# A change to a kernel

A Trainium2 kernel in Tile. Each change is traced through the code before it is run; then its result is given, and at the end why.

## The inputs

From the reference program:

~~~python
kernel_name = 'mk_prb_d1_jaxref_r4_4aa810'
~~~

The reference program's inputs, by name, type and shape:

~~~text
L0_attn_hidden_states: float32 [4, 1024, 512]
L0_attn_Wq: float32 [512, 2048]
L0_attn_bq: float32 [2048]
L0_attn_Wcmp: float32 [512, 1]
L0_attn_bcmp: float32 [1]
L0_attn_Wk: float32 [512, 128]
L0_attn_bk: float32 [128]
L0_attn_Wv: float32 [512, 128]
L0_attn_bv: float32 [128]
L0_attn_Wlk: float32 [512, 2048]
L0_attn_blk: float32 [2048]
L0_attn_Wlv: float32 [512, 2048]
L0_attn_blv: float32 [2048]
L0_attn_qn_w: float32 [128]
L0_attn_kn_w: float32 [128]
L0_attn_Wo: float32 [2048, 512]
L0_attn_bo: float32 [512]
L0_ffn_input2: float32 [512, 512]
L0_ffn_scale: float32 []
L0_ffn_scale1: float32 []
~~~

## The kernel

This version passes the check below.

~~~python
import math
from contextlib import ExitStack
import numpy as np
import concourse.bass as bass
import concourse.tile as tile
from concourse import mybir
from concourse.bass import ds, ts
from concourse.masks import make_identity
from concourse._compat import with_exitstack
F32 = mybir.dt.float32
BF16 = mybir.dt.bfloat16
U32 = mybir.dt.uint32
AF = mybir.ActivationFunctionType
ALU = mybir.AluOpType
AX = mybir.AxisListType
P = 128
D = 128
RATIO = 4
ROPE = 64
HALF = ROPE // 2
BLK = 32
NB = P // BLK
EPS_LN = 1e-5
EPS_RMS = 1e-6
NEG = -1e30
TAKEN = 3e38
TAKEN_FROM = 1e38
FP8_MIN_NORMAL = 2.0**-6
FP8_OVERFLOW = 1.1 * 2.0**119
@with_exitstack
def kernel_body(
    ctx: ExitStack,
    tc: tile.TileContext,
    hidden: bass.AP,
    Wq: bass.AP,
    bq: bass.AP,
    Wcmp: bass.AP,
    bcmp: bass.AP,
    Wk: bass.AP,
    bk: bass.AP,
    Wv: bass.AP,
    bv: bass.AP,
    Wlk: bass.AP,
    blk: bass.AP,
    Wlv: bass.AP,
    blv: bass.AP,
    qn_w: bass.AP,
    kn_w: bass.AP,
    Wo: bass.AP,
    bo: bass.AP,
    input2: bass.AP,
    scale: bass.AP,
    scale1: bass.AP,
    rope: bass.AP,
    rows: bass.AP,
    out: bass.AP,
):
    nc = tc.nc
    B, S, HID = hidden.shape
    NH = Wq.shape[1] // D
    KK = HID // P
    NCH = S // P
    NU = NH // 2
    NE = P // RATIO
    NT = B * NCH
    NN = NT * NU
    assert S // RATIO <= 2 * P and NU == 8 and HID == 512
    const = ctx.enter_context(tc.tile_pool(name="const", bufs=1))
    work = ctx.enter_context(tc.tile_pool(name="work", bufs=2))
    dram = ctx.enter_context(tc.tile_pool(name="dram", bufs=2, space=bass.MemoryType.DRAM))
    psum = ctx.enter_context(tc.tile_pool(name="psum", bufs=2, space=bass.MemoryType.PSUM))
    def blocks(v):
        return v.rearrange("p (b i) -> p b i", i=BLK)
    def scratch(name, shape=(P, 512), dtype=F32):
        return work.tile(list(shape), dtype, tag="scratch", name=name, bufs=2)
    def pp(name):
        return psum.tile([P, 512], F32, tag="pp", name=name, bufs=2)
    ctx.enter_context(tc.manual_schedule())
    x_tiles, angles = {}, {}
    def load_x(t, purpose):
        b, c = divmod(t, NCH)
        xt = work.tile([P, HID], F32, tag="x", name=f"x_{purpose}_{t}")
        nc.sync.dma_start(xt, hidden[b, ts(c, P), :])
        x_tiles[purpose, t] = xt
    def load_angles(t):
        c = t % NCH
        cs = work.tile([P, ROPE], F32, tag="cs", name=f"cs_{t}")
        nc.sync.dma_start(cs, rope[ts(c, P), :])
        cse = work.tile([NE, ROPE], F32, tag="cse", name=f"cse_{t}")
        nc.sync.dma_start(
            cse, rope.rearrange("(n r) f -> n r f", r=RATIO)[ts(c, NE), RATIO - 1, :]
        )
        angles[t] = (cs, cse)
    wqk_sb = [const.tile([P, KK, 512], F32, name=f"wqk_{u}") for u in range(NU)]
    wlv_sb = [const.tile([P, KK, 256], F32, name=f"wlv_{u}") for u in range(NU)]
    wo_sb = [const.tile([P, 2, HID], F32, name=f"wo_{u}") for u in range(NU)]
    def load_wqk(u, engine):
        for i, w in enumerate((Wq, Wlk)):
            engine.dma_start(
                wqk_sb[u][:, :, ts(i, 256)], w[:, ts(u, 256)].rearrange("(k p) n -> p k n", p=P)
            )
    def load_wlv(u, engine):
        engine.dma_start(wlv_sb[u], Wlv[:, ts(u, 256)].rearrange("(k p) n -> p k n", p=P))
    def load_wo(u, engine):
        engine.dma_start(wo_sb[u], Wo[ts(u, 256), :].rearrange("(h p) n -> p h n", p=P))
    wkv_sb = const.tile([P, KK, 2 * D + 1], F32, name="wkv_sb")
    bias_f = work.tile([P, 1024], F32, tag="probT", name="bias_f", bufs=1)[0:BLK, 0:512]
    bkv_sb = const.tile([NE, 2 * D], F32, name="bkv_sb")
    norm_w = const.tile([P, 2, D], F32, name="norm_w")
    bcmp_sb = const.tile([P, 1], F32, name="bcmp_sb")
    scales = const.tile([P, 2], F32, name="scales")
    blv_n = work.tile([P, 2, P], F32, tag="cT", name="blv_n", bufs=1)[0:NH, 0, :]
    load_x(0, "norm")
    nc.vector.memset(bias_f, 0.0)
    nc.scalar.dma_start(bias_f[0:NU, 0:256], bq.rearrange("(u n) -> u n", u=NU))
    nc.scalar.dma_start(bias_f[0:NU, 256:512], blk.rearrange("(u n) -> u n", u=NU))
    load_wqk(0, nc.sync)
    with nc.allow_non_contiguous_dma(reason="512 words once"):
        nc.scalar.dma_start(
            wkv_sb[:, :, 2 * D : 2 * D + 1], Wcmp.rearrange("(k p) o -> p k o", p=P)
        )
    nc.sync.dma_start(wkv_sb[:, :, 0:D], Wk.rearrange("(k p) n -> p k n", p=P))
    nc.sync.dma_start(wkv_sb[:, :, D : 2 * D], Wv.rearrange("(k p) n -> p k n", p=P))
    nc.scalar.dma_start(norm_w[:, 0, :], qn_w.partition_broadcast(P))
    nc.scalar.dma_start(norm_w[:, 1, :], kn_w.partition_broadcast(P))
    nc.scalar.dma_start(bcmp_sb, bcmp.partition_broadcast(P))
    load_wqk(1, nc.sync)
    load_angles(0)
    nc.scalar.dma_start(bkv_sb[:, 0:D], bk.partition_broadcast(NE))
    nc.scalar.dma_start(bkv_sb[:, D : 2 * D], bv.partition_broadcast(NE))
    load_x(1, "norm")
    load_wqk(2, nc.sync)
    load_wlv(0, nc.sync)
    load_wlv(1, nc.sync)
    load_wlv(2, nc.sync)
    load_angles(1)
    def late_loads():
        nc.scalar.dma_start(blv_n, blv.rearrange("(h d) -> h d", h=NH))
        nc.scalar.dma_start(scales[:, 0:1], scale.partition_broadcast(P))
        nc.scalar.dma_start(scales[:, 1:2], scale1.partition_broadcast(P))
    bias_b = const.tile([P, 512], BF16, name="bias_b")
    nc.vector.memset(bias_b, 0.0)
    nhalf = const.tile([P, 4], F32, name="nhalf")
    nc.vector.memset(nhalf, -0.5)
    logits = const.tile([P, BLK], F32, name="logits")
    nc.vector.memset(logits, 0.0)
    picks = const.tile([P, NE], F32, name="picks")
    ident = const.tile([P, P], F32, name="ident")
    make_identity(nc, ident)
    inv = const.tile([P, 1], F32, name="inv")
    sel = const.tile([P, NU], BF16, name="sel")
    mask_b = const.tile([P, 2 * P + NE], BF16, name="mask_b")
    bo_sb = const.tile([P, HID], F32, name="bo_sb")
    blvT = const.tile([P, NH], F32, name="blvT")
    def small_constants():
        nc.vector.tensor_scalar(
            norm_w[:, 0, :], norm_w[:, 0, :], 1.0 / math.sqrt(D), None, ALU.mult
        )
        part = work.tile([P, 1024], F32, tag="probB", name="part", bufs=1).bitcast(BF16)
        part = part[0:BLK, 0:512]
        nc.vector.tensor_copy(bias_b[0:BLK, :], bias_f)
        nc.vector.tensor_tensor(bias_f, bias_f, bias_b[0:BLK, :], ALU.subtract)
        nc.vector.tensor_copy(part, bias_f)
        nc.vector.tensor_copy(bias_b[BLK : 2 * BLK, :], part)
        nc.vector.tensor_tensor(bias_f, bias_f, part, ALU.subtract)
        nc.vector.tensor_copy(bias_b[2 * BLK : 3 * BLK, :], bias_f)
        nc.vector.tensor_tensor(
            sel, ident[:, 0:NU], ident[:, BLK : BLK + NU], ALU.add
        )
        nc.vector.tensor_tensor(
            sel, sel, ident[:, 2 * BLK : 2 * BLK + NU], ALU.add
        )
    def pick_tokens():
        nc.gpsimd.memset(picks, 1.0)
        for base, step, mult in ((0, -RATIO, 1), (RATIO - 1, RATIO, -1)):
            nc.gpsimd.affine_select(
                out=picks,
                in_=picks,
                compare_op=ALU.is_ge,
                fill=0.0,
                base=base,
                pattern=[[step, NE]],
                channel_multiplier=mult,
            )
    def masks():
        mask_f = scratch("mask_f")
        nc.gpsimd.memset(mask_f[:, 0 : 2 * P + NE], 0.0)
        for cols, step, base, mult in (
            (ds(0, P), 1, 0, -1),
            (ds(P, P), -1, 0, 1),
            (ds(2 * P, NE), -RATIO, 1 - RATIO, 1),
        ):
            n = NE if step == -RATIO else P
            nc.gpsimd.affine_select(
                out=mask_f[:, cols],
                in_=mask_f[:, cols],
                compare_op=ALU.is_ge,
                fill=NEG,
                base=base,
                pattern=[[step, n]],
                channel_multiplier=mult,
            )
        nc.vector.tensor_copy(mask_b, mask_f[:, 0 : 2 * P + NE])
    def late_constants():
        nc.scalar.dma_start(bo_sb, bo.partition_broadcast(P))
        nc.vector.tensor_tensor(inv, scales[:, 0:1], scales[:, 1:2], ALU.mult)
        nc.vector.reciprocal(inv, inv)
        bp = pp("blvT_ps")
        nc.tensor.transpose(bp[:, 0:NH], blv_n, ident[:NH, :NH])
        nc.scalar.activation(blvT, bp[:, 0:NH], AF.Copy, scale=0.5)
    first_row = {}
    def load_first_row(u):
        row = work.tile([P, 1024], F32, tag="probB", name=f"first_row_{u}", bufs=1)[:, 0:512]
        for i, w in enumerate((Wq, Wlk)):
            nc.sync.dma_start(row[:, ts(i, 256)], w[0, ts(u, 256)].partition_broadcast(P))
        first_row[u] = row
    def fold_first_row(u):
        w = wqk_sb[u]
        nc.vector.tensor_tensor(
            w, w, first_row.pop(u).unsqueeze(1).to_broadcast([P, KK, 512]), ALU.subtract
        )
        for i, bias in enumerate((bq, blk)):
            nc.sync.dma_start(
                w[0:1, 0, ts(i, 256)], bias[ts(u, 256)].partition_broadcast(1)
            )
    def quantize(dst, src, scalar, tag, m=None):
        v = scratch(f"qv_{tag}") if tag[0] == "x" else src
        if m is None:
            m = scratch(f"qm_{tag}")
        nc.vector.tensor_scalar(v, src, scalar, None, ALU.mult)
        nc.vector.tensor_scalar(
            m.bitcast(U32), v.bitcast(U32), 0x7F800000, None, ALU.bitwise_and
        )
        nc.vector.tensor_scalar(m, m, FP8_MIN_NORMAL, 1.5 * 2.0**20, ALU.max, ALU.mult)
        nc.gpsimd.tensor_tensor(v, v, m, ALU.add)
        yield
        nc.gpsimd.tensor_tensor(v, v, m, ALU.subtract)
        yield
        nc.gpsimd.tensor_scalar(m, v, FP8_OVERFLOW, 0.0, ALU.mult, ALU.mult)
        yield
        nc.gpsimd.tensor_tensor(dst, v, m, ALU.add)
        yield
    w2_sb = const.tile([P, KK, HID], BF16, name="w2_sb")
    w2_raw = [wo_sb[NU // 2 + k][:, 0, :] for k in range(KK)]
    def round_w2():
        for k in range(KK):
            spare = wo_sb[NU // 2 + k][:, 1, :]
            yield from quantize(w2_sb[:, k, :], w2_raw[k], scales[:, 1:2], f"w2_{k}", spare)
    def rstd_of(ss, n, mul, eps, name):
        r = work.tile([P, 4], F32, tag="rstd", name=name, bufs=4)
        r = r[: ss.shape[0], 0:n]
        nc.gpsimd.tensor_scalar(r, ss, mul, eps, ALU.mult, ALU.add)
        nc.gpsimd.tensor_tensor(r, r, nhalf[: ss.shape[0], 0:n], ALU.pow)
        return r
    def square_sum(acc, src, name):
        junk = work.tile([P, D], BF16, tag="junk", name=f"junk_{name}", bufs=1)
        nc.scalar.activation(junk[: src.shape[0]], src, AF.Square, accum_out=acc)
    def rotate(th, cs, nh, a, name):
        p = th.shape[0]
        a = a.rearrange("p (h t f) -> p h t f", h=nh, t=2)
        bb = work.tile([p, nh, 2, HALF], F32, tag=f"ropeb{nh}", name=f"rb_{name}", bufs=1)
        x12 = th[:, :, 0:ROPE].rearrange("p h (t f) -> p h t f", t=2)
        def wide(v):
            return v.unsqueeze(1).unsqueeze(1).to_broadcast([p, nh, 2, HALF])
        nc.gpsimd.tensor_tensor(bb, x12, wide(cs[:, HALF:ROPE]), ALU.mult)
        yield
        nc.vector.tensor_tensor(a, x12, wide(cs[:, 0:HALF]), ALU.mult)
        yield
        nc.vector.tensor_tensor(x12[:, :, 0, :], a[:, :, 0, :], bb[:, :, 1, :], ALU.subtract)
        nc.vector.tensor_tensor(x12[:, :, 1, :], a[:, :, 1, :], bb[:, :, 0, :], ALU.add)
    entries = {}
    chunks = {}
    def chunk_prep(t):
        b, c = divmod(t, NCH)
        xt = x_tiles.pop(("norm", t))
        if c == 0:
            entries[b] = (
                work.tile([P, 2 * P], F32, tag="ckT", name=f"ckT_{b}"),
                work.tile([P, 2, D], F32, tag="cv", name=f"cv_{b}"),
            )
        ckT, cv = entries[b]
        st = work.tile([P, 8], F32, tag="lnst", name=f"lnst_{t}")
        nc.vector.bn_stats(st[:, 0:6], xt)
        nc.vector.bn_aggr(st[:, 6:8], st[:, 0:6])
        r = rstd_of(st[:, 7:8], 1, 1.0, EPS_LN, f"lnr_{t}")
        yield "A0"
        if c == 0:
            nc.gpsimd.memset(cv, 0.0)
        yield "B0"
        xn = None
        if t:
            off = work.tile([P, 2], F32, tag="off", name=f"off_{t}")
            nc.gpsimd.tensor_scalar(off[:, 0:1], st[:, 6:7], -1.0, None, ALU.mult)
            nc.scalar.activation(
                xt, xt, AF.Identity, bias=off[:, 0:1], scale=1.0, accum_out=off[:, 1:2]
            )
            nc.gpsimd.tensor_scalar(off[:, 1:2], off[:, 1:2], 1.0 / HID, None, ALU.mult)
        else:
            xn = scratch(f"xn_{t}")
            nc.vector.tensor_scalar(xn, xt, st[:, 6:7], r, ALU.subtract, ALU.mult)
        yield "A1"
        if t:
            xn = scratch(f"xn_{t}")
            nc.vector.tensor_scalar(xn, xt, off[:, 1:2], r, ALU.subtract, ALU.mult)
        yield "B1"
        xp = pp(f"xp_{t}")
        for k in range(KK):
            nc.tensor.transpose(xp[:, ts(k, P)], xn[:, ts(k, P)], ident)
        yield "A2"
        xnT = work.tile([P, KK + 1, P], F32, tag="xnT", name=f"xnT_{t}")
        nc.scalar.copy(xnT[:, 0:KK, :].rearrange("p k s -> p (k s)"), xp)
        if t:
            nc.scalar.copy(xnT[:, KK, :], xp[:, 0:P])
            nc.vector.memset(xnT[0:1, KK, :], 1.0)
        chunks[t] = xnT
        yield "B2"
        yp = pp(f"yp_{t}")
        for k in range(KK):
            nc.tensor.matmul(
                yp[:, 0 : 2 * D + 1],
                xnT[:, k, :],
                wkv_sb[:, k, :],
                start=(k == 0),
                stop=(k == KK - 1),
            )
        yield "A3"
        y = scratch(f"y_{t}")[:, 0 : 2 * D + 1]
        nc.scalar.copy(y[:, 0 : 2 * D], yp[:, 0 : 2 * D])
        nc.gpsimd.memset(y[:, 2 * D : 2 * D + 1], 1.0)
        nc.vector.tensor_scalar(
            logits[:, 0:1], yp[:, 2 * D : 2 * D + 1], bcmp_sb, None, ALU.add
        )
        row = work.tile([P, 2, BLK], F32, tag="row", name=f"row_{t}", bufs=1)
        red = work.tile([P, BLK // RATIO], F32, tag="red", name=f"red_{t}", bufs=1)
        nc.vector.transpose(row[:, 0, :], logits)
        fours = row[:, 0, :].rearrange("p (n r) -> p n r", r=RATIO)
        nc.vector.tensor_reduce(red, fours, AX.X, ALU.max)
        nc.vector.tensor_tensor(
            fours, fours, red.unsqueeze(2).to_broadcast([P, BLK // RATIO, RATIO]), ALU.subtract
        )
        nc.scalar.activation(row[:, 0, :], row[:, 0, :], AF.Exp)
        yield "B3"
        yield "A4"
        spread_w = work.tile([P, NE], F32, tag="spread", name=f"spread_{t}", bufs=1)
        nc.vector.transpose(row[:, 1, :], row[:, 0, :])
        nc.vector.tensor_scalar(spread_w, picks, row[:, 1, 0:1], None, ALU.mult)
        yield "B4"
        ep = pp(f"ep_{t}")
        nc.tensor.matmul(ep[0:NE, 0 : 2 * D + 1], spread_w, y, start=True, stop=True)
        yield "A5"
        total = work.tile([NE, 1], F32, tag="total", name=f"total_{t}", bufs=1)
        kv = work.tile([NE, 2, D], F32, tag="kv", name=f"kv_{t}", bufs=1)
        nc.vector.reciprocal(total, ep[0:NE, 2 * D : 2 * D + 1])
        nc.vector.scalar_tensor_tensor(
            kv.rearrange("p h d -> p (h d)"),
            ep[0:NE, 0 : 2 * D],
            total,
            bkv_sb,
            ALU.mult,
            ALU.add,
        )
        yield "B5"
        g, o = divmod(c * NE, P)
        nc.scalar.copy(cv[o : o + NE, g, :], kv[:, 1, :])
        ess = work.tile([NE, 1], F32, tag="ess", name=f"ess_{t}", bufs=1)
        square_sum(ess, kv[:, 0, :], f"e{t}")
        er = rstd_of(ess, 1, 1.0 / D, EPS_RMS, f"er_{t}")
        yield "A6"
        yield "B6"
        ck = kv[:, 0:1, :]
        nc.vector.scalar_tensor_tensor(
            ck[:, 0, :], ck[:, 0, :], er, norm_w[0:NE, 1, :], ALU.mult, ALU.mult
        )
        ra = work.tile([NE, ROPE], F32, tag="ra_e", name=f"ra_e{t}", bufs=1)
        rotation = rotate(ck, angles[t][1], 1, ra, f"e{t}")
        next(rotation)
        next(rotation)
        yield "A7"
        for _ in rotation:
            pass
        yield "B7"
        cp = pp(f"cp_{t}")
        nc.tensor.transpose(cp[:, 0:NE], ck[:, 0, :], ident[:NE, :NE])
        yield "A8"
        nc.scalar.copy(ckT[:, ts(c, NE)], cp[:, 0:NE])
        yield "B8"
    def chunk_eight(t):
        yield
        xt, xnT = x_tiles["sum", t], chunks[t]
        x8 = work.tile([P, KK * P], BF16, tag="x8", name=f"x8_{t}", bufs=1)
        src = xnT[:, 0:KK, :].rearrange("p k s -> p (k s)")
        yield from quantize(x8, src, scales[:, 0:1], f"x_{t}")
        yield
        fp = pp(f"fp_{t}")
        for k in range(KK):
            nc.tensor.matmul(
                fp, x8[:, ts(k, P)], w2_sb[:, k, :], start=(k == 0), stop=(k == KK - 1)
            )
        yield
        f = scratch(f"f_{t}")
        nc.vector.scalar_tensor_tensor(f, fp, inv, bo_sb, ALU.mult, ALU.add)
        nc.gpsimd.tensor_tensor(xt, xt, f, ALU.add)
    units = {}
    def place(n):
        return divmod(n, NU)
    def queries(n):
        t, u = place(n)
        xnT = chunks[t]
        qp = psum.tile([P, 512], F32, tag="qp", name=f"qp_{n}")
        for k in range(KK):
            nc.tensor.matmul(
                qp,
                xnT[:, k if k or not t else KK, :],
                wqk_sb[u][:, k, :],
                start=(k == 0),
                stop=(t > 0 and k == KK - 1),
            )
        if not t:
            nc.tensor.matmul(
                qp, sel[:, u : u + 1].to_broadcast([P, P]), bias_b, start=False, stop=True
            )
        ss = work.tile([P, 4], F32, tag="ss", name=f"ss_{n}")
        units[n] = {"qp": qp, "ss": ss}
    def squares(n, heads):
        w = units[n]
        for i in heads:
            square_sum(w["ss"][:, i : i + 1], w["qp"][:, ts(i, D)], f"{n}_{i}")
    def spread(n):
        w = units[n]
        w["r"] = rstd_of(w["ss"], 4, 1.0 / D, EPS_RMS, f"r_{n}")
    def normalize(n, heads):
        w = units[n]
        qp, r = w["qp"], w["r"]
        if "th" not in w:
            w["th"] = work.tile([P, 4, D], F32, tag="th", name=f"th_{n}", bufs=1)
        th = w["th"]
        for i in heads:
            nc.vector.scalar_tensor_tensor(
                th[:, i, :],
                qp[:, ts(i, D)],
                r[:, i : i + 1],
                norm_w[:, i // 2, :],
                ALU.mult,
                ALU.mult,
            )
    def rotation_of(n):
        w = units[n]
        th = w["th"]
        w.pop("qp")
        thb = work.tile([P, NB, 2, 2 * BLK], F32, tag="thb", name=f"thb_{n}", bufs=1)
        spare = thb.rearrange("p b t x -> p (b t x)")[:, 0 : 4 * ROPE]
        w["rotation"] = rotate(th, angles[place(n)[0]][0], 4, spare, f"{n}")
        next(w["rotation"])
        w["thb"] = thb
    def go_on_rotating(n):
        next(units[n]["rotation"])
    def end_rotation(n):
        for _ in units[n].pop("rotation"):
            pass
    def by_dma(n):
        return NU <= n < NN - 1
    def turn_keys_here(n):
        w = units[n]
        th = w.pop("th")
        w.pop("thb")
        w["tq"] = tq = pp(f"tq_{n}")
        for i in range(4):
            nc.tensor.transpose(tq[:, ts(i, P)], th[:, i, :], ident)
    def keep_keys(n):
        w = units[n]
        tq = w.pop("tq").rearrange("p (t g a i) -> p t g a i", t=2, g=2, a=NB)
        qT, lkT = key_tiles(n)
        nc.scalar.copy(qT.rearrange("p a (i g) -> p g a i", g=2), tq[:, 0])
        nc.scalar.copy(lkT.rearrange("p a (g i) -> p g a i", g=2), tq[:, 1])
    def key_tiles(n):
        w = units[n]
        qT = work.tile([P, NB, 2 * BLK], F32, tag="qT", name=f"qT_{n}", bufs=3)
        lkT = work.tile([P, NB, 2 * BLK], F32, tag="lkT", name=f"lkT_{n}", bufs=NU + 3)
        w["qT"], w["lkT"] = qT.rearrange("p a (i g) -> p (a i) g", g=2), lkT
        return qT, lkT
    def turn_keys(n):
        w = units[n]
        th = w.pop("th").rearrange("p g (b i) -> p b g i", i=BLK)
        thb = w.pop("thb")
        nc.vector.transpose(
            thb[:, :, 0, :].rearrange("p b (i g) -> p b g i", g=2), th[:, :, 0:2, :]
        )
        nc.vector.transpose(
            thb[:, :, 1, :].rearrange("p b (g i) -> p b g i", g=2), th[:, :, 2:4, :]
        )
        turned = dram.tile([NB, NB, BLK, 4 * BLK], F32, tag="qk", name=f"qk_{n}")
        for a in range(NB):
            nc.sync.dma_start(
                turned[a].rearrange("b j x -> j b x"),
                thb[ds(a * BLK, BLK)].rearrange("p b t x -> p b (t x)"),
            )
        w["turned"] = turned
    def fetch_keys(n):
        w = units[n]
        turned = w.pop("turned").rearrange("a b j (t x) -> t (b j) a x", t=2)
        for tile_, of in zip(key_tiles(n), (0, 1)):
            nc.sync.dma_start(tile_, turned[of])
    def values_of(n):
        t, u = place(n)
        xnT = chunks[t]
        vp = pp(f"vp_{n}")
        for k in range(KK):
            nc.tensor.matmul(
                vp[:, 0:256],
                xnT[:, k, :],
                wlv_sb[u][:, k, :],
                start=(k == 0),
                stop=(k == KK - 1),
            )
        units[n]["vp"] = vp
    def keep_values(n):
        w = units[n]
        lv = work.tile([P, 2, D], F32, tag="lv", name=f"lv_{n}", bufs=NU + 2)
        nc.scalar.copy(lv.rearrange("p h d -> p (h d)"), w.pop("vp")[:, 0:256])
        w["lv"] = lv
    probs = [work.tile([P, 512], F32, name=f"prob_{h}", bufs=1) for h in range(2)]
    def columns(n):
        t, _ = place(n)
        c = t % NCH
        lo = 0 if c else P
        m = (c + 1) * NE
        return c, m, ds(lo, 2 * P - lo), ds(2 * P, m)
    def scores(n, h):
        t, _ = place(n)
        c, m, loc, spa = columns(n)
        w = units[n]
        qT, lkT = w["qT"], w["lkT"]
        ckT, _ = entries[t // NCH]
        if not h:
            w["sc"] = psum.tile([P, 2, 512], F32, tag="sc", name=f"sc_{n}", bufs=1)
        sc = w["sc"][:, h, :]
        q = qT[:, :, h]
        if c:
            nc.tensor.matmul(
                blocks(sc[:, 0:P]),
                q,
                units[n - NU]["lkT"][:, :, ds(h * BLK, BLK)],
                start=True,
                stop=True,
            )
        nc.tensor.matmul(
            blocks(sc[:, P : 2 * P]), q, lkT[:, :, ds(h * BLK, BLK)], start=True, stop=True
        )
        nc.tensor.matmul(sc[:, spa], q, ckT[:, 0:m], start=True, stop=True)
    def weigh(n):
        c, m, loc, spa = columns(n)
        w = units[n]
        sc = w.pop("sc")
        top = work.tile([P, 2, 8], F32, tag="top", name=f"top_{n}")
        neg = [
            [
                work.tile([P, 1], F32, tag=f"neg_{h}_{part}", name=f"neg_{h}_{part}_{n}")
                for part in range(2)
            ]
            for h in range(2)
        ]
        tot = work.tile([P, 2, 2], F32, tag="tot", name=f"tot_{n}")
        taken = work.tile([P, 2, 2 * P], BF16, tag="taken", name=f"taken_{n}", bufs=1)
        if n % (NU * NCH) == 0:
            for prob in probs:
                nc.gpsimd.memset(prob[:, 2 * P + NE : 4 * P], 0.0)
        for h in range(2):
            nc.vector.tensor_tensor_reduce(
                sc[:, h, loc],
                sc[:, h, loc],
                mask_b[:, loc],
                -1.0,
                TAKEN,
                ALU.add,
                ALU.min,
                neg[h][0],
            )
        last = sc[:, :, ds(2 * P + m - NE, NE)]
        nc.vector.tensor_tensor(
            last,
            last,
            mask_b[:, 2 * P : 2 * P + NE].unsqueeze(1).to_broadcast([P, 2, NE]),
            ALU.add,
        )
        for h in range(2):
            nc.vector.max(top[:, h, :], sc[:, h, spa])
            nc.vector.tensor_scalar(
                neg[h][1], top[:, h, 0:1], -1.0, 1e29, ALU.mult, ALU.min
            )
            nc.vector.match_replace(taken[:, h, 0:m], top[:, h, :], sc[:, h, spa], TAKEN)
        for h in range(2):
            nc.scalar.activation(
                probs[h][:, loc],
                sc[:, h, loc],
                AF.Exp,
                bias=neg[h][0],
                scale=-1.0,
                accum_out=tot[:, h, 0:1],
            )
            nc.scalar.activation(probs[h][:, spa], sc[:, h, spa], AF.Exp, bias=neg[h][1])
        w.update(tot=tot, taken=taken)
    def settle(n):
        c, m, loc, spa = columns(n)
        w = units[n]
        tot, taken = w["tot"], w.pop("taken")
        for h in range(2):
            nc.vector.scalar_tensor_tensor(
                probs[h][:, spa],
                taken[:, h, 0:m],
                TAKEN_FROM,
                probs[h][:, spa],
                ALU.is_ge,
                ALU.mult,
                accum_out=tot[:, h, 1:2],
            )
        nc.vector.tensor_scalar(tot, tot, 1e-9, None, ALU.max)
        nc.vector.reciprocal(tot, tot)
        for h in range(2):
            nc.vector.tensor_scalar(
                probs[h][:, spa], probs[h][:, spa], tot[:, h, 1:2], None, ALU.mult
            )
    def settle_window(n):
        _, _, loc, _ = columns(n)
        tot = units[n].pop("tot")
        for h in range(2):
            nc.scalar.mul(probs[h][:, loc], probs[h][:, loc], tot[:, h, 0:1])
    def parts_of(n):
        c, m, _, _ = columns(n)
        return range(0 if c else 1, 3 if m <= P else 4)
    def of_heads(tile_, n):
        g = 2 * len(parts_of(n))
        return tile_[:, 0 : NB * g * BLK].rearrange("p (b g i) -> p b g i", g=g, i=BLK)
    def turn(n):
        parts = parts_of(n)
        g = len(parts)
        pb = work.tile([P, 1024], F32, tag="probB", name=f"probB_{n}", bufs=1)
        pb = of_heads(pb, n)
        for h in range(2):
            prob = probs[h]
            nc.vector.transpose(
                pb[:, :, ds(h * g, g), :],
                prob[:, parts[0] * P : (parts[-1] + 1) * P].rearrange(
                    "p (g b i) -> p b g i", b=NB, i=BLK
                ),
            )
        turned = dram.tile([P, 1024], F32, tag="pr", name=f"pr_{n}")
        turned = turned[:, 0 : NB * 2 * g * BLK]
        nc.sync.dma_start(turned, pb.rearrange("p b g i -> p (b g i)"))
        units[n]["pr"] = turned
    def turn_here(n):
        w, parts = units[n], parts_of(n)
        g = len(parts)
        w["tp"] = []
        for h in range(2):
            prob = probs[h]
            if h and g == 2:
                tp = tp[:, g * P :]
            else:
                tp = pp(f"tp_{n}_{h}")
            for i in range(g):
                nc.tensor.transpose(tp[:, ts(i, P)], prob[:, ts(parts[i], P)], ident)
            w["tp"].append(tp[:, 0 : g * P])
    def keep_turned(n):
        w, g = units[n], len(parts_of(n))
        probT = work.tile([P, 1024], F32, tag="probT", name=f"probT_{n}", bufs=1)
        probT = of_heads(probT, n)
        for h, tp in enumerate(w.pop("tp")):
            nc.scalar.copy(
                probT[:, :, ds(h * g, g), :],
                tp.rearrange("p (g a i) -> p a g i", a=NB, i=BLK),
            )
        w["probT"] = probT
    def fetch(n):
        probT = work.tile([P, 1024], F32, tag="probT", name=f"probT_{n}", bufs=1)
        probT = of_heads(probT, n)
        turned = units[n].pop("pr").rearrange("(a j) (b x) -> b j a x", a=NB, b=NB)
        for b in range(NB):
            nc.sync.dma_start(
                probT[ds(b * BLK, BLK)].rearrange("j a g i -> j a (g i)"), turned[b]
            )
        units[n]["probT"] = probT
    def values(n):
        t, _ = place(n)
        _, cv = entries[t // NCH]
        w, parts = units[n], parts_of(n)
        cp = psum.tile([P, 2, P], F32, tag="ctx", name=f"cp_{n}", bufs=1)
        probT = w.pop("probT")
        for h in range(2):
            for i in parts:
                if i < 2:
                    v = (w if i else units[n - NU])["lv"][:, h, :]
                else:
                    v = cv[:, i - 2, :]
                nc.tensor.matmul(
                    blocks(cp[:, h, :]),
                    v,
                    probT[:, :, h * len(parts) + i - parts[0], :],
                    start=(i == parts[0]),
                    stop=(i == parts[-1]),
                )
        w["cp"] = cp
    def keep_context(n):
        _, u = place(n)
        w = units[n]
        cT = work.tile([P, 2, P], F32, tag="cT", name=f"cT_{n}", bufs=1)
        cp = w.pop("cp")
        for h in range(2):
            nc.scalar.activation(
                cT[:, h, :],
                cp[:, h, :],
                AF.Identity,
                bias=blvT[:, 2 * u + h : 2 * u + h + 1],
                scale=0.5,
            )
        w["cT"] = cT
    outs = {}
    def to_output(n):
        t, u = place(n)
        b, c = divmod(t, NCH)
        if u == 0:
            outs[t] = psum.tile([P, HID], F32, tag="out", name=f"op_{t}", bufs=1)
        op, cT = outs[t], units[n].pop("cT")
        for h in range(2):
            nc.tensor.matmul(
                op,
                cT[:, h, :],
                wo_sb[u][:, h, :],
                start=(u == 0 and h == 0),
                stop=(u == NU - 1 and h == 1),
            )
        if u == NU - 1:
            xt = x_tiles.pop(("sum", t))
            nc.vector.tensor_tensor(xt, xt, op, ALU.add)
            nc.sync.dma_start(out[b, ts(c, P), :], xt)
    running = []
    def steps(n=1):
        for g in running:
            for _ in range(n):
                next(g, None)
    def until(g, step):
        for at in g:
            if at == step:
                break
    def for_unit(n, *todo):
        if 0 <= n < NN:
            for f, *more in todo:
                f(n, *more)
    warm = pp("warm")
    for _ in range(12):
        nc.tensor.matmul(warm, bias_b[:, 0:P], bias_b, start=True, stop=True)
    first, rounding = chunk_prep(0), round_w2()
    until(first, "A1")
    until(first, "B2")
    small_constants()
    pick_tokens()
    masks()
    for s in range(-3, NN + 2):
        t, u = place(s)
        if s == -2 or u == 7 and 0 <= t and t + 2 < NT:
            running = [*running[-2:], chunk_prep(t + 2)]
        if u == 3 and 0 <= t < NT:
            load_x(t, "sum")
        if u == 5 and 0 <= t < NT:
            running = [*running[-2:], chunk_eight(t)]
        if u == 4 and 0 <= t and t + 2 < NT:
            load_x(t + 2, "norm")
        for_unit(s, (scores, 0), (scores, 1))
        for_unit(s - 2, (keep_context,))
        for_unit(s, (weigh,))
        if 0 <= s < NU - 1:
            for_unit(s + 1, (turn_keys_here,))
        for_unit(s + 3, (queries,))
        if s < 0:
            for_unit(s + 1, (turn_keys_here,))
            until(first, ("B3", "B6", "B7")[s + 3])
        for_unit(s + 2, (normalize, (0, 1, 2)))
        for_unit(s, (settle,))
        for_unit(s + 2, (normalize, (3,)), (rotation_of,))
        for_unit(s, (settle_window,))
        for_unit(s + 2, (go_on_rotating,))
        if by_dma(s):
            turn(s)
        steps()
        for_unit(s + 3, (squares, (0, 1, 2, 3)), (spread,))
        if s + 1 < NU:
            for_unit(s + 1, (keep_keys,))
        for_unit(s - 2, (to_output,))
        steps()
        for_unit(s + 2, (end_rotation,))
        if s + 2 >= NU:
            for_unit(s + 2, (turn_keys,))
        for_unit(s + 1, (values_of,))
        if s == -1:
            until(first, "B8")
        if not by_dma(s):
            for_unit(s, (turn_here,))
        for_unit(s - 1, (values,))
        if by_dma(s):
            fetch(s)
        else:
            for_unit(s, (keep_turned,))
        if s + 2 >= NU:
            for_unit(s + 2, (fetch_keys,))
        for_unit(s + 1, (keep_values,))
        if 0 <= s < NU:
            fold_first_row(s)
        if 0 <= s + 1 < NU:
            load_first_row(s + 1)
        if s < NU:
            if s == -2:
                late_loads()
            if s == -1:
                late_constants()
                for k in range(KK):
                    nc.scalar.dma_start(w2_raw[k], input2[ts(k, P), :])
            if 0 <= s < KK:
                for _ in range(4):
                    next(rounding, None)
            if 3 <= s + 6 < NU:
                load_wqk(s + 6, nc.scalar)
            if 3 <= s + 4 < NU:
                load_wlv(s + 4, nc.scalar)
            if 0 <= s + 1 < NU:
                load_wo(s + 1, nc.scalar)
        if u == 6 and 0 <= t and t + 2 < NT:
            load_angles(t + 2)
        units.pop(s - 1 - NU, None)
_INS = [
    "L0_attn_hidden_states", "L0_attn_Wq", "L0_attn_bq", "L0_attn_Wcmp", "L0_attn_bcmp",
    "L0_attn_Wk", "L0_attn_bk", "L0_attn_Wv", "L0_attn_bv", "L0_attn_Wlk", "L0_attn_blk",
    "L0_attn_Wlv", "L0_attn_blv", "L0_attn_qn_w", "L0_attn_kn_w", "L0_attn_Wo", "L0_attn_bo",
    "L0_ffn_input2", "L0_ffn_scale", "L0_ffn_scale1",
]
_OUTS = [((4, 1024, 512), "float32")]
def _constants(seq):
    freq = np.float32(1.0) / np.float32(10000.0) ** (
        np.arange(HALF, dtype=np.float32) * np.float32(2.0 / ROPE)
    )
    ang = np.arange(seq, dtype=np.float32)[:, None] * freq[None, :]
    rope = np.concatenate([np.cos(ang), np.sin(ang)], axis=1).astype(np.float32)
    r = np.arange(P) % 32
    rows = [(r // 3 == s) for s in range(3)] + [(r % 3 == k) for k in range(3)]
    return {"rope": rope, "rows": np.stack(rows, axis=1).astype(np.float32)}
def kernel(**inputs):
    import concourse.bacc as _bacc
    from concourse.bass_utils import run_bass_kernel_spmd as _run
    nc = _bacc.Bacc("TRN2", target_bir_lowering=False, num_devices=1)
    given = {name: np.ascontiguousarray(inputs[name]).reshape(np.shape(inputs[name]) or (1,)) for name in _INS}
    given.update(_constants(given[_INS[0]].shape[1]))
    arrays, args = {}, []
    for name, a in given.items():
        arrays[f"in_{name}_dram"] = a
        args.append(
            nc.dram_tensor(
                f"in_{name}_dram", a.shape, mybir.dt.from_np(a.dtype), kind="ExternalInput"
            ).ap()
        )
    for i, (shape, dtype) in enumerate(_OUTS):
        dt = mybir.dt.from_np(np.dtype(dtype))
        args.append(nc.dram_tensor(f"out_{i}_dram", shape, dt, kind="ExternalOutput").ap())
    with tile.TileContext(nc) as tc:
        kernel_body(tc, *args)
    r = _run(nc, [arrays], core_ids=[0])
    return r.results[0]["out_0_dram"]
~~~

## The check

Each version is built for the chip and then run in the instruction-level simulator with its race detector on. The run must end, and the outputs must be finite and agree with the reference within bounds. A version can fail by a data race, a semaphore race, a deadlock, NaN or inf, wrong values, a read of memory that it has not written, or a refusal by the build. The simulator fills memory that was never written with NaN and refuses most reads of bytes that still belong to an earlier tile. Tile gives a tile its slot at its first write; tiles of one tag take their slots in the order in which the code first writes them, while other ready work may be reordered; a deadlock over slots is found when the kernel is built.

## Change 1, to the kernel above

~~~diff
--- before.py
+++ after.py
@@ -766,13 +766,12 @@
             load_x(t + 2, "norm")
         for_unit(s, (scores, 0), (scores, 1))
         for_unit(s - 2, (keep_context,))
+        if s < NU - 1:
+            for_unit(s + 1, (turn_keys_here,), (keep_keys,))
         for_unit(s, (weigh,))
-        if 0 <= s < NU - 1:
-            for_unit(s + 1, (turn_keys_here,))
         for_unit(s + 3, (queries,))
         if s < 0:
-            for_unit(s + 1, (turn_keys_here,))
-            until(first, ("B3", "B6", "B7")[s + 3])
+            until(first, ("B3", "B6", "A8")[s + 3])
         for_unit(s + 2, (normalize, (0, 1, 2)))
         for_unit(s, (settle,))
         for_unit(s + 2, (normalize, (3,)), (rotation_of,))
@@ -782,16 +781,12 @@
             turn(s)
         steps()
         for_unit(s + 3, (squares, (0, 1, 2, 3)), (spread,))
-        if s + 1 < NU:
-            for_unit(s + 1, (keep_keys,))
         for_unit(s - 2, (to_output,))
         steps()
         for_unit(s + 2, (end_rotation,))
         if s + 2 >= NU:
             for_unit(s + 2, (turn_keys,))
         for_unit(s + 1, (values_of,))
-        if s == -1:
-            until(first, "B8")
         if not by_dma(s):
             for_unit(s, (turn_here,))
         for_unit(s - 1, (values,))
@@ -811,9 +806,10 @@
                 late_loads()
             if s == -1:
                 late_constants()
+            if s == 1:
                 for k in range(KK):
                     nc.scalar.dma_start(w2_raw[k], input2[ts(k, P), :])
-            if 0 <= s < KK:
+            if 2 <= s < 2 + KK:
                 for _ in range(4):
                     next(rounding, None)
             if 3 <= s + 6 < NU:
~~~

### Trace

1. The hunks, in order.
 - Hunk 1 (a): `turn_keys_here` and `keep_keys` for unit s+1 now stand together before `weigh(s)`, under `if s < NU - 1`. Touched: PSUM tag `pp` (tile `tq_n`), SBUF tags `th`, `qT` (3 slots), `lkT` (11 slots).
 - Hunk 1 (b): the s < 0 copy of `turn_keys_here` is removed, and `until(first, ...)` at s = -1 goes to `"A8"` instead of `"B7"`. Touched: `first = chunk_prep(0)`, `cp_0` (`pp`), `ckT_0`.
 - Hunk 2 (a): the old `keep_keys` call after `spread` goes.
 - Hunk 2 (b): `if s == -1: until(first, "B8")` goes.
 - Hunk 3: the `w2_raw` loads move from s = -1 to s = 1, and rounding moves from s = 0..3 to s = 2..5. Touched: `wo_sb[4..7]`, `w2_sb`, `scales`.

2. Hunk 1 (a), coverage. Does each unit still get its keys exactly once? Before, units 1..7 were turned at s = 0..6 and unit 0 at s = -1; keys were kept while s+1 < 8. Now s = -1..6 gives n = 0..7, and s = -3, -2 give n = -2, -1, which `for_unit` drops through `0 <= n < NN`. From n = 8 `turn_keys` takes over, because `s + 2 >= NU`. The sets are equal, so coverage closes.

3. Hunk 1 (a), data. At s = -1, is `th_0` complete? `normalize(0)`, `rotation_of(0)`, `go_on_rotating(0)` and `end_rotation(0)` all run at s = -2. `th` has one slot, and `th_1` is first written by `normalize(1)` at s = -1, after `turn_keys_here(0)`. At s = 3, `th_4` was finished at s = 2 and its four transposes precede `normalize(5)`. At s = 6, `th_7` is read before `normalize(8)`. Tile orders those accesses as reads before a reused slot. Closed.

4. Hunk 1 (a), slots. Can `pp` with two slots block? `tq_n` is written by four transposes and its two `nc.scalar.copy` readers follow at once, so its release no longer waits past `queries` or `steps`. Holding it for less time removes a pressure point. `qT_{s+1}` needs the slot of `qT_{s-2}`, whose last reader is `scores(s-2)`, two trips back. `lkT_n` at n ≤ 7 takes fresh slots out of 11. The copies read PSUM on ScalarE and write SBUF, which the engine may do. Closed.

5. Hunk 1 (b) and hunk 2 (b) together. How far does `first` run now? The sequence at the end of `chunk_prep` is:
 `yield "B7"`
 `cp = pp(f"cp_{t}")`, `nc.tensor.transpose(cp[:, 0:NE], ck[:, 0, :], ident[:NE, :NE])`
 `yield "A8"`
 `nc.scalar.copy(ckT[:, ts(c, NE)], cp[:, 0:NE])`
 `yield "B8"`.
 `until` breaks out as soon as the yielded value equals the target. With target `"A8"` the generator is suspended after the transpose and before the copy.

6. Who resumes it? The calls on `first` are `until(first, "A1")`, `until(first, "B2")`, and the loop's `until(first, (...)[s + 3])` for s = -3, -2, -1. The last, `until(first, "B8")`, is deleted. Could `steps()` advance it? `running` starts empty and gains `chunk_prep(t + 2)` at s = -2, where t = -1, so chunk 1; later entries are chunks 2 and up, and `chunk_eight(t)`. `first` is never put there. A generator discarded at function end does not execute the lines after its yield. So the copy into `ckT_0[:, 0:32]` is never emitted.

7. Who else could write `ckT_0[:, 0:32]` before its reader? `entries[0]` is created at c = 0 with `work.tile([P, 2 * P], F32, tag="ckT", ...)`; only `cv` gets a memset. Chunks 1..7 of batch 0 write `ckT[:, ts(c, NE)]`, that is columns 32..255, never 0..31. Chunk 1 gets two `next` calls per trip from s = -2, and its copy sits in the 18th, which is the second call of s = 6. No write reaches the tile at all before s = 6.

8. The first reader: at s = 0, `scores(0, 0)` has c = 0, m = 32, and issues `nc.tensor.matmul(sc[:, spa], q, ckT[:, 0:m], start=True, stop=True)`. It reads `ckT_0[:, 0:32]`, which no instruction has written. Since Tile gives a slot at the first write, the tile does not even own bytes at that point in the program; the simulator's unwritten memory is NaN or bytes of another tile. The read is issued on every schedule, and `scores(0, 1)` repeats it. Finding: a read of memory never written.

9. Is the batch-1 case hit too? Chunk 8 comes through `running`, where `next` goes on past A8 to the end, so `ckT` of batches 1..3 is written in full. Only batch 0 lacks its first 32 columns, but every chunk of batch 0 reads `ckT[:, 0:m]` from column 0.

10. `cp_0` in `pp` now has a writer and no reader. Does it hold a slot for good? Its release depends only on the accessors it has, the transpose, so the slot frees. No deadlock follows from it.

11. Hunk 2 (a): is the removed `keep_keys` the only call? Step 2 shows that the new place covers n = 0..7. Closed.

12. Hunk 3: `w2_raw[k]` is `wo_sb[4 + k][:, 0, :]`, loaded at s = 1. `quantize` has four yields, and four `next` calls per trip finish one k, so k = 0..3 are done at s = 2, 3, 4, 5. `load_wo(s + 1)` overwrites `wo_sb[4]` at s = 3, `wo_sb[5]` at s = 4, `wo_sb[6]` at s = 5 and `wo_sb[7]` at s = 6, each one trip after its rounding. Reader of `w2_sb`: `chunk_eight(0)` joins at s = 5 and reaches its matmuls on its seventh `next`, at s = 8. `scales` arrives at s = -2. Closed.

13. Weighing. The key moves and the later rounding hold. The missing copy into `ckT_0` is certain and is met at the first `scores`, before any output. Whether the builder names it first as an unallocated tile or the simulator as unwritten bytes is not printed. Either way it is a read without a write; the NaN in the outputs would be its later trace. Forecast: the version fails on the read of unwritten `ckT_0`.

Verdict before the run: it reads memory that it has not written, or goes out of bounds (chance of passing: 3 in 100).

### Result

The version read memory that it had not written, or went out of bounds.

~~~text
RuntimeError: Attempt to read data for sbuf tensor ckT_0_164 (id: 56) accessed memory that's uninitialized
~~~

## Trying a fix

Steps 5 to 8 of the trace found this fault: `ckT_0` in the message is the tile whose columns 0:32 lose their copy to the stop at `"A8"`. The repair must let `first` reach `"B8"` before s = 0; moving that last target suffices and keeps the later call deleted.

~~~diff
--- before.py
+++ after.py
@@ -772,5 +772,5 @@
         for_unit(s + 3, (queries,))
         if s < 0:
-            until(first, ("B3", "B6", "A8")[s + 3])
+            until(first, ("B3", "B6", "B8")[s + 3])
         for_unit(s + 2, (normalize, (0, 1, 2)))
         for_unit(s, (settle,))
~~~

At s = -1 the transpose into `cp_0` and its copy into `ckT_0[:, 0:32]` now stand together, one trip before `scores(0, 0)` reads them. `cp_0` is read before `vp_0` and `blvT_ps` are written, so two `pp` slots suffice. The copy stands earlier on ScalarE than in the kernel before the change, but waits only for work already issued. The remaining risk is that the moved `w2_raw` loads or key copies hide a second fault; their order and counts close on a recount. Chance of passing: 93 in 100.

The patched version passed the check.

The passing run confirms that the forgotten copy was the only fault the check met; the patched version was not run on a chip. The patch cures the fault: the copy is emitted again, before the first `scores`. The key moves and the later rounding ran only together, so neither hunk is proven alone.

## Why change 1 failed

The rule that decides the case comes from the code: a Python generator emits nothing after the yield at which it is abandoned. Before the change, the deleted `until(first, "B8")` protected these lines, since it resumed `first` at s = -1.

The message does not name the reading instruction; by the order of the code it is likely the sparse matmul of `scores(0, 0)`.

On a chip (not run) the matmul would take whatever SBUF held there as the compressed keys of chunk 0, and every chunk of batch 0 reads those columns, so its scores would be wrong.

The trace in hindsight. The forecast was right. Steps 5 and 6 decided it, and step 8 placed the read at s = 0 with m = 32.

The counts of steps 7 and 12 hold on a recount: 18 yields in `chunk_prep`, chunk 1's copy in the second call of s = 6, and `chunk_eight(0)` reaching its matmuls on the seventh `next`, at s = 8.

Step 13 left open whether build or simulator would object; the message is a failed read of uninitialized memory and does not name the stage that raised it. Step 10's slot release for `cp_0` held in the failing version: the failing run reported no deadlock; in the patched version `cp_0` has its reader again. The key moves and later rounding of steps 2 to 4 and 12 stand unchanged in the patched version, which passed.

To carry over. When a change deletes or retargets a call that advances a generator of instructions, find what code lies after the last yield reached and whether any remaining caller resumes it before the first reader of what that code writes.
